# A change to a kernel

A Trainium2 kernel in raw Bass. Each change is traced through the code before it is run; then its result is given, and at the end why.

## The inputs

From the reference program:

~~~python
kernel_name = 'mk_adj_preln_d1_adj_512_c38185'
_drawn_inputs = setup_inputs
def setup_inputs(seed: int = 0):
    np.random.seed(seed)
    _w = jnp.asarray
    def _rec_inputs():
        import jax
        import jax.numpy as jnp
        _gk = jax.random.key(seed)
        x = -0.0005963 + 1.001 * jax.random.normal(jax.random.fold_in(_gk, 1), (6144, 512), jnp.float32)
        _w = (1.0 + jnp.arange(6144, dtype=jnp.float32)) ** -0.5
        _w = _w / _w.mean()
        _pij = jnp.clip(0.000651042 * _w[:, None] * _w[None, :], 0.0, 1.0)
        _a = jax.random.uniform(jax.random.fold_in(_gk, 2), (6144, 6144)) < _pij
        adj = _a.astype(jnp.int32)
        return x, adj
    x, adj = _rec_inputs()
    def _L0_gnn_setup():
        import jax, jax.numpy as jnp
        import numpy as np
        N = 6144
        IN_FEATS = 512
        OUT_FEATS = 64
        NHEADS = 8
        ALPHA = 0.2
        NEG_BIG = -9000000000000000.0
        key = jax.random.key(seed)
        k_x, k_adj, k_w, k_a1, k_a2 = jax.random.split(key, 5)
        x = jax.random.normal(k_x, (N, IN_FEATS), dtype=jnp.float32)
        adj = jax.random.randint(k_adj, (N, N), 0, 2, dtype=jnp.int32)
        gain = 1.414
        bw = gain * np.sqrt(6.0 / (IN_FEATS + OUT_FEATS))
        W = jax.random.uniform(k_w, (NHEADS, IN_FEATS, OUT_FEATS), jnp.float32, -bw, bw)
        ba = gain * np.sqrt(6.0 / (OUT_FEATS + 1))
        a1 = jax.random.uniform(k_a1, (NHEADS, OUT_FEATS), jnp.float32, -ba, ba)
        a2 = jax.random.uniform(k_a2, (NHEADS, OUT_FEATS), jnp.float32, -ba, ba)
        return {'x': x, 'adj': adj, 'W': W, 'a1': a1, 'a2': a2}
    _L0_gnn_all = _L0_gnn_setup()
    _L0_gnn_in = {k: v for k, v in _L0_gnn_all.items() if k in ('W', 'a1', 'a2', )}
    del _L0_gnn_all
    return {
        "x": x,
        "adj": adj,
        "L0_gnn_W": _L0_gnn_in["W"],
        "L0_gnn_a1": _L0_gnn_in["a1"],
        "L0_gnn_a2": _L0_gnn_in["a2"],
    }
def setup_inputs(seed=0):
    import zlib
    import numpy as np
    out = dict(_drawn_inputs(seed))
    spreads = {}
    factors = {}
    for name, (base, spread) in spreads.items():
        noise = np.random.default_rng([zlib.crc32(name.encode()), seed]).standard_normal(out[name].shape)
        drawn = base * np.exp(spread * noise) if base else spread * noise
        out[name] = jnp.asarray(drawn.astype(out[name].dtype))
    for name, factor in factors.items():
        out[name] = (out[name] * factor).astype(out[name].dtype)
    return out
~~~

## The kernel

This version passes the check below. Parts that the changes do not touch are left out, as marked.

~~~python
# ... lines 1 to 3 stand in the diff
F32 = mybir.dt.float32
BF16 = mybir.dt.bfloat16
I32 = mybir.dt.int32
ALU = mybir.AluOpType
ACT = mybir.ActivationFunctionType
AX = mybir.AxisListType
P = 128
N = 6144
D = 512
H = 8
F = 64
HF = H * F
TILES = N // P
KC = D // P
# ... lines 18 to 21 left out
FLAG_SPREAD = 60.0
STEP = 1 << 14
INFO = 2 + 2 * H
GROUP = 1024
# ... lines 26 to 32 stand in the diff
    marks = sorted(marks)
    kept = [0]
    for m in marks[1:]:
        if m - kept[-1] >= narrowest:
# ... lines 37 to 43 stand in the diff
        self.tile, self.lo, self.hi, self.slots = tile, lo, hi, slots
        self.direct, self.rest = blocks
        self.segments = [s for s in segments if lo <= s[0] < hi]
        self.kind, self.place, self.first, self.last = kind, place, first, last
# ... lines 48 to 52 left out
def make_visits():
    visits = []
    eighths = [128 * round(N * (k / 8) ** 2 / 128) for k in range(9)]
    fine = cuts(96, eighths)
# ... lines 57 to 63 stand in the diff
        visits.append(Visit(t, 0, N, middle, 24, edge_blocks(t), "B", t, True, True))
    wide = even_shares(4)
    for t in range(12, TILES):
        visits.append(Visit(t, 0, N, wide, 16, edge_blocks(t), "C", t - 12, True, True))
    return visits
VISITS = make_visits()
V = len(VISITS)
# ... lines 71 to 77 stand in the diff
class Unit:
    def __init__(self, parts, group):
        v = VISITS[parts[0]]
        self.parts, self.group, self.tile, self.kind, self.slots = parts, group, v.tile, v.kind, v.slots
        self.direct, self.rest, self.first, self.last = v.direct, v.rest, v.first, v.last
# ... lines 83 to 85 left out
def make_units():
    units, v, group = [], 0, 0
    while v < len(VISITS):
        a = VISITS[v]
        b = VISITS[v + 1] if v + 1 < len(VISITS) else a
# ... lines 91 to 100 left out
RESTS = max(u.rests for u in UNITS)
def broadcast_rows(ap, rows=P):
    return bass.AP(tensor=ap.tensor, offset=ap.offset, ap=[[0, rows]] + list(ap.ap))
def S1(sb):
    return sb["s12"][:, 0]
def S2(sb):
# ... lines 107 to 127 stand in the diff
        product = ctx.enter_context(nc.sbuf_tensor("product", [P, 2, 2, H, F], F32))
        w_loaded, a_loaded, ones_set = (ctx.enter_context(nc.semaphore(n)) for n in ("w_loaded", "a_loaded", "ones_set"))
        product_done, folded = (ctx.enter_context(nc.semaphore(n)) for n in ("product_done", "folded"))
        block = ctx.enter_context(nc.Block())
        @block.sync
        def _(sp):
            sp.dma_start(sb["x_rows"][:, 0], x[0:P]).then_inc(sb["x_loaded"][0], 16)
            sp.dma_start(a_rows[:, 0], broadcast_rows(a1)).then_inc(a_loaded, 16)
            sp.dma_start(a_rows[:, 1], broadcast_rows(a2)).then_inc(a_loaded, 16)
            for kc in range(KC):
                sp.dma_start(sb["W"][:, kc, :].rearrange("p (h f) -> p h f", h=H),
                             W[:, kc * P:(kc + 1) * P, :].rearrange("h p f -> p h f")).then_inc(w_loaded, 16)
# ... lines 140 to 146 stand in the diff
            pool.wait_ge(ones_set, 1)
            nc.gpsimd.affine_select(out=sb["ident"][:], in_=sb["ones"][:], compare_op=ALU.is_equal, fill=0.0,
# ... lines 149 to 157 stand in the diff
                dve.wait_ge(product_done, kc + 1)
                nc.vector.tensor_reduce(sb["Wa"][:, kc, :], product[:, kc % 2].rearrange("p a h f -> p (a h) f"),
                                        AX.X, ALU.add).then_inc(folded, 1)
            dve.wait_ge(a_loaded, 32)
            for kc in range(KC):
# ... lines 163 to 165 left out
                nc.vector.tensor_tensor(product[:, kc % 2], sb["W"][:, kc, :].rearrange("p (h f) -> p h f", h=H)
                                        .unsqueeze(1).to_broadcast([P, 2, H, F]), a_rows[:], ALU.mult).then_inc(product_done, 1)
# ... lines 168 to 170 left out
def project_and_scan(nc, sb, x, adj, table):
    of_tile = [[v for v in VISITS if v.tile == t] for t in range(TILES)]
    x_rows, adj_rows, x_loaded, adj_loaded = (sb[n] for n in ("x_rows", "adj_rows", "x_loaded", "adj_loaded"))
    HB = 3
    with ExitStack() as ctx:
        def buf(name, shape, dtype=F32):
            return ctx.enter_context(nc.sbuf_tensor(name, shape, dtype))
        def psum(name, shape):
            return ctx.enter_context(nc.psum_tensor(name, shape, F32))
        def sem(name):
            return ctx.enter_context(nc.semaphore(name))
        stats = buf("stats", [P, TILES, 6])
        both, gap = buf("both", [P, TILES, 3]), buf("gap", [P, TILES, 3])
        weight_of_gap, minus_half, eps = buf("weight_of_gap", [P, 1]), buf("minus_half", [P, 1]), buf("eps", [P, 1])
# ... lines 185 to 194 stand in the diff
        stats_done, moment_step, squares_done, std_done = sem("stats_done"), sem("moment_step"), sem("squares_done"), sem("std_done")
# ... lines 196 to 207 stand in the diff
        def _(sp):
            for t in range(TILES):
                if t >= 1:
                    sp.wait_ge(h_copied, t)
                    sp.dma_start(table[(t - 1) * P:t * P], h_rows[:, (t - 1) % HB]).then_inc(stored[(t - 1) % HB], 16)
                if t + XB < TILES:
# ... lines 214 to 222 stand in the diff
                sp.wait_ge(stored[u], 16 * (TILES // HB))
        @block.vector
        def _(dve):
            def moments(t):
                if t < TILES:
                    dve.wait_ge(x_loaded[t % XB], 16 * (t // XB + 1))
                    nc.vector.bn_stats(stats[:, t], x_rows[:, t % XB]).then_inc(stats_done, 1)
            def scale(t):
# ... lines 231 to 248 stand in the diff
                for v in shares:
                    steps = 2 * (v.slots // 8) - 1
# ... lines 251 to 258 stand in the diff
                        dve.wait_ge(cut_step, cut + n)
                    else:
                        dve.wait_ge(cands_ready, t)
                    if n % 2 == 0:
                        nc.vector.max(best, part).then_inc(cut_step, 1)
                    else:
                        nc.vector.match_replace(part, best, part, 0.0).then_inc(cut_step, 1)
                    return
            def steps_of(t):
# ... lines 268 to 284 stand in the diff
                cut = 0
                for which, v in enumerate(shares):
                    steps, u = 2 * (v.slots // 8) - 1, which % 2
                    width = 8 * len(v.segments)
                    dve.wait_ge(segments_done, ends[which])
                    begin, end = ends[which], ends[min(which + 1, len(shares) - 1)]
                    for n in range(steps):
                        r = n // 2
                        best = found[:, u, 8 * r:8 * r + 8]
                        if n:
                            dve.wait_ge(crowd_step, cut)
                        if n % 2 == 0:
                            nc.vector.max(best, cands[:, u, 0:width]).then_inc(crowd_step, 1)
                        else:
                            nc.vector.match_replace(cands[:, u, 0:width], best, cands[:, u, 0:width], -1.0).then_inc(crowd_step, 1)
# ... lines 300 to 303 left out
                    nc.vector.tensor_scalar(sb["info" + v.kind][:, v.place, 0:v.slots], found[:, u, 0:v.slots],
                                            -float(STEP), 0.0, ALU.add, ALU.max).then_inc(crowd_done, 1)
                    if which == 0:
                        moments(2)
                        scale(1)
            moments(0)
            moments(1)
# ... lines 311 to 341 stand in the diff
                    act.wait_ge(squares_done, t + 1)
                    nc.scalar.activation(std[:, t:t + 1], squares[:, t:t + 1], ACT.Sqrt, bias=eps[:], scale=1.0 / D).then_inc(std_done, 1)
            def norm(t):
                if t < TILES:
# ... lines 346 to 348 left out
                    nc.scalar.activation(normed[:, t % 2], x_rows[:, t % XB], ACT.Relu, bias=shift[:, t:t + 1],
                                         scale=rstd[:, t:t + 1]).then_inc(norm_done, 1)
# ... lines 351 to 364 left out
            deviation(0)
            norm(0)
            deviation(1)
# ... lines 368 to 378 stand in the diff
            def turn(t):
                if t < TILES:
                    pe.wait_ge(norm_done, t + 1)
# ... lines 382 to 400 left out
        def _(pool):
            nc.gpsimd.memset(weight_of_gap[:], D / 4.0).then_inc(consts_set, 1)
# ... lines 403 to 406 left out
            def spread(t):
# ... lines 408 to 410 left out
                nc.gpsimd.tensor_tensor(both[:, t], stats[:, t, 0:3], stats[:, t, 3:6], ALU.add).then_inc(moment_step, 1)
                nc.gpsimd.tensor_tensor(gap[:, t, 0:1], stats[:, t, 4:5], stats[:, t, 1:2], ALU.subtract).then_inc(moment_step, 1)
                pool.wait_ge(moment_step, 4 * t + 2)
                nc.gpsimd.tensor_tensor(gap[:, t, 1:2], gap[:, t, 0:1], gap[:, t, 0:1], ALU.mult).then_inc(moment_step, 1)
                pool.wait_ge(moment_step, 4 * t + 3)
                nc.gpsimd.tensor_tensor(gap[:, t, 2:3], gap[:, t, 1:2], weight_of_gap[:], ALU.mult).then_inc(moment_step, 1)
                pool.wait_ge(moment_step, 4 * t + 4)
                nc.gpsimd.tensor_tensor(squares[:, t:t + 1], both[:, t, 2:3], gap[:, t, 2:3], ALU.add).then_inc(squares_done, 1)
            def offset(t):
# ... lines 420 to 422 left out
                nc.gpsimd.tensor_tensor(scaled[:, t:t + 1], both[:, t, 1:2], rstd[:, t:t + 1], ALU.mult).then_inc(scaled_done, 1)
                pool.wait_ge(scaled_done, t + 1)
                nc.gpsimd.tensor_tensor(shift[:, t:t + 1], scaled[:, t:t + 1], minus_half[:], ALU.mult).then_inc(shift_done, 1)
            def add_up(t):
                pool.wait_ge(h_copied, t + 1)
# ... lines 428 to 459 stand in the diff
            for t in range(TILES):
                offset(t + 1)
                spread(t + 2)
# ... lines 463 to 469 stand in the diff
        def buf(name, shape, dtype=F32):
            return ctx.enter_context(nc.sbuf_tensor(name, shape, dtype))
        def sem(name):
            return ctx.enter_context(nc.semaphore(name))
        used = {kind: buf("used" + kind, [P, COUNT[kind], SLOTS[kind]]) for kind in "ABC"}
# ... lines 475 to 481 stand in the diff
        raw, bound = buf("raw", [P, TILES, H]), sb["bound"]
        flags, worst = buf("flags", [P, TILES + V + H]), buf("worst", [P, 1])
        mean_row, flag_f = buf("mean_row", [1, 2, TABLE]), buf("flag_f", [1, 1])
# ... lines 485 to 488 left out
        made, step, summed, stored = sem("made"), sem("step"), sem("summed"), sem("mean_stored")
        degrees_ready, extremes_ready = sem("degrees_ready"), sem("extremes_ready")
        worst_ready, mean_ready, filled = sem("worst_ready"), sem("mean_ready"), sem("filled")
# ... lines 492 to 501 left out
        def _(pool):
# ... lines 503 to 505 left out
            for v0, v1 in runs(lambda v: v.direct):
                ins = nc.gpsimd.memset(taken[:, v0:v1], float(VISITS[v0].direct))
            ins.then_inc(filled, 1)
            nc.gpsimd.affine_select(out=earlier[:], in_=sb["ones"][:], compare_op=ALU.is_gt, fill=0.0,
# ... lines 510 to 512 left out
        def _(dve):
            n = [0]
            def did(ins):
                n[0] += 1
                ins.then_inc(step, 1)
            def settle():
                dve.wait_ge(step, n[0])
            for kind in "ABC":
# ... lines 521 to 533 stand in the diff
            did(nc.vector.tensor_copy(in_slots[:, 2:TILES], degree[:, 10:V]))
            settle()
            did(nc.vector.tensor_scalar(listed[:], listed[:], 0.0, None, ALU.max))
            settle()
            dve.sem_inc(degrees_ready, 1)
            for v0, v1 in runs(lambda v: (v.kind, v.direct)):
                w = VISITS[v0]
                did(nc.vector.tensor_scalar(falling[:, v0:v1, 0:w.direct], sb["info" + w.kind][:, w.place:w.place + v1 - v0, 0:w.direct],
                                            -1.0, float(N + 1), ALU.mult, ALU.add))
            did(nc.vector.tensor_scalar(empty[:, 0:1], in_slots[:, 0:1], 0.0, None, ALU.is_equal))
            did(nc.vector.tensor_scalar(empty[:, 8:9], in_slots[:, 1:2], 0.0, None, ALU.is_equal))
            did(nc.vector.tensor_scalar(empty[:, 10:V], in_slots[:, 2:TILES], 0.0, None, ALU.is_equal))
# ... lines 546 to 574 left out
            for kind in "ABC":
                f, c, s = FIRST[kind], COUNT[kind], SLOTS[kind]
                info = sb["info" + kind]
                did(nc.vector.tensor_tensor(info[:, :, s:s + 1], psA[:, f:f + c].unsqueeze(2), taken[:, f:f + c].unsqueeze(2),
                                            ALU.subtract))
                did(nc.vector.tensor_copy(info[:, :, s + 1:s + 2], row_no[:].unsqueeze(2).to_broadcast([P, c, 1])))
                shares = {"A": [(0, 8, 0, 1)], "B": [(0, 2, 1, 1), (2, 12, 2, 10)], "C": [(0, 36, 12, 36)]}[kind]
                for p0, p1, t0, nt in shares:
                    for src, o in ((S1(sb), 2), (bound, 2 + H)):
                        part = src[:, t0:t0 + nt]
# ... lines 585 to 593 stand in the diff
            settle()
            did(nc.vector.tensor_reduce(worst[:], flags[:], AX.X, ALU.max))
            settle()
            dve.sem_inc(worst_ready, 1)
            dve.wait_ge(summed, 4)
            did(nc.vector.tensor_scalar(mean_row[:, 0, 0:HF], psC[0:1, 0:HF], 1.0 / N, None, ALU.mult))
            did(nc.vector.tensor_copy(mean_row[:, 0, HF:TABLE], bound8[0:1, 0:H]))
            did(nc.vector.memset(mean_row[:, 1, HF:TABLE], NEG_BIG))
# ... lines 602 to 604 left out
            did(nc.vector.tensor_scalar(flag_f[:], psA[0:1, 0:1], 0.0, None, ALU.is_gt))
# ... lines 606 to 608 left out
        def _(pe):
# ... lines 610 to 614 left out
            nc.tensor.matmul(psB[:, 0:V], sb["ones"][:], listed[:], start=True, stop=True).then_inc(summed, 1)
            pe.wait_ge(extremes_ready, 1)
            nc.tensor.matmul(psD[:, 0:2 * H], sb["ones"][0:H, :], ext[:], start=True, stop=True).then_inc(summed, 1)
            nc.tensor.matmul(psC[:, 0:HF], sb["ones"][:], sb["node_sum"][:], start=True, stop=True).then_inc(summed, 1)
            pe.wait_ge(worst_ready, 1)
            nc.tensor.matmul(psA[0:1, 0:1], worst[:], sb["ones"][:, 0:1], start=True, stop=True).then_inc(summed, 1)
        @block.sync
        def _(sp):
            sp.wait_ge(mean_ready, 1)
            sp.dma_start(table[N:N + 2].rearrange("(o r) d -> o r d", o=1), mean_row[:]).then_inc(stored, 16)
            sp.wait_ge(stored, 16)
def attend_edges(nc, sb, x, table, out):
    AHEAD, TURNS = 3, 4
    with ExitStack() as ctx:
        def buf(name, shape, dtype=F32):
            return ctx.enter_context(nc.sbuf_tensor(name, shape, dtype))
        def psum(name, shape):
            return ctx.enter_context(nc.psum_tensor(name, shape, F32))
        def sem(name):
            return ctx.enter_context(nc.semaphore(name))
# ... lines 635 to 638 left out
        slot, key = buf("slot", [P, RESTS]), buf("key", [P, RESTS])
# ... lines 640 to 649 left out
        gathered = [sem(f"gathered{u}") for u in range(AHEAD)]
        x_loaded, stored = ([sem(f"{n}{u}") for u in range(2)] for n in ("xe_loaded", "out_stored"))
        made = sem("counted")
        squared, owners, looked_up, facts_done = sem("squared"), sem("owners"), sem("looked_up"), sem("facts_done")
        front_step, columns, added_s, leaky, shifted = sem("front_step"), sem("columns"), sem("added_s"), sem("leaky"), sem("shifted")
        turned, weights, weighted, summed = sem("turned"), sem("weights"), sem("weighted"), sem("rows_summed")
        weights_kept = sem("weights_kept")
        below_done, agg_done, grown_done, finished = sem("below_done"), sem("agg_done"), sem("grown_done"), sem("finished")
        recips, kept_done = sem("recips"), sem("kept_done")
# ... lines 659 to 677 left out
        def _(pool):
# ... lines 679 to 695 left out
        def _(sp):
# ... lines 697 to 711 left out
        def _(act):
# ... lines 713 to 729 left out
            def grow(g):
                w = GROUPED[g]
                act.wait_ge(agg_done, g + 1)
                nc.scalar.activation(below[:, 0:w.n], agg[:, g % 2, 0:w.n], ACT.Relu, scale=-1.0).then_inc(below_done, 1)
                act.wait_ge(below_done, g + 1)
                nc.scalar.activation(grown[:, g % 2, 0:w.n], below[:, 0:w.n], ACT.Exp, scale=-1.0).then_inc(grown_done, 1)
# ... lines 736 to 755 left out
        def _(dve):
# ... lines 757 to 768 left out
            def front(u):
# ... lines 770 to 776 left out
                nc.vector.tensor_tensor(slot[:, 0:q].rearrange("p (a r) -> p a r", a=w.n),
                                        list_no[:, 0:w.rest].unsqueeze(1).to_broadcast([P, w.n, w.rest]),
                                        rows[:, :, s].rearrange("p (a r) -> p a r", a=w.n), ALU.subtract).then_inc(front_step, 1)
                dve.wait_ge(front_step, 4 * u + 1)
                nc.vector.tensor_tensor(pick, edge_no[:, 0:s].unsqueeze(1).to_broadcast([P, q, s]),
                                        slot[:, 0:q].unsqueeze(2).to_broadcast([P, q, s]), ALU.is_equal).then_inc(front_step, 1)
                dve.wait_ge(front_step, 4 * u + 2)
                nc.vector.tensor_tensor(pick, pick, rows[:, :, 0:s], ALU.mult).then_inc(front_step, 1)
                dve.wait_ge(front_step, 4 * u + 3)
                nc.vector.tensor_reduce(key[:, 0:q], pick, AX.X, ALU.add).then_inc(front_step, 1)
# ... lines 787 to 789 left out
                nc.vector.tensor_scalar(column[:, u % AHEAD, 0:q], key[:, 0:q], -1.0, float(N + 1), ALU.mult, ALU.add).then_inc(columns, 1)
# ... lines 791 to 801 left out
            def score_edges(u):
# ... lines 803 to 806 left out
                nc.vector.tensor_tensor(by_part(score[:, 0, 0:d], w), by_part(nodes[:, k, 0:d, HF:TABLE], w), of_parts(S1(sb), w),
                                        ALU.add).then_inc(added_s, 1)
                nc.vector.tensor_tensor(score[:, 0, d:b], nodes[:, k, d:b, HF:TABLE], rows[:, :, s + 2:s + 2 + H],
                                        ALU.add).then_inc(added_s, 1)
                dve.wait_ge(added_s, 2 * u + 2)
                nc.vector.scalar_tensor_tensor(score[:, 1, 0:b], score[:, 0, 0:b], ALPHA, score[:, 0, 0:b],
                                               ALU.mult, ALU.max).then_inc(leaky, 1)
# ... lines 814 to 816 left out
                nc.vector.tensor_tensor(by_part(score[:, 2, 0:d], w), by_part(score[:, 1, 0:d], w), of_parts(sb["bound"], w),
                                        ALU.subtract).then_inc(shifted, 1)
                nc.vector.tensor_tensor(score[:, 2, d:b], score[:, 1, d:b], rows[:, :, s + 2 + H:s + INFO],
                                        ALU.subtract).then_inc(shifted, 1)
            def weigh(u):
# ... lines 822 to 825 left out
                for lo, hi in ((0, w.directs), (w.directs, w.blocks)):
                    nc.vector.tensor_tensor(by_head(weighted_h, u % 2, lo, hi), by_head(nodes, u % AHEAD, lo, hi),
                                            psW[:, lo:hi].unsqueeze(3).to_broadcast([P, hi - lo, H, F]),
                                            ALU.mult).then_inc(weighted, 1)
            def normalise(g):
# ... lines 831 to 837 left out
                nc.vector.tensor_tensor(by_head(agg, o, 0, w.n), by_head(psO, o, 0, w.n),
                                        recip[:, 0:w.n * H].rearrange("p (a h) -> p a h", h=H).unsqueeze(3).to_broadcast([P, w.n, H, F]),
                                        ALU.mult).then_inc(agg_done, 1)
                dve.wait_ge(agg_done, g + 1)
                dve.wait_ge(x_loaded[o], 16 * (g // 2 + 1))
                nc.vector.scalar_tensor_tensor(kept[:, o, 0:w.n], agg[:, o, 0:w.n], 0.0, x_part[:, o, 0:w.n],
                                               ALU.max, ALU.add).then_inc(kept_done, 1)
            def finish(g):
# ... lines 846 to 850 left out
                nc.vector.scalar_tensor_tensor(result[:, o, 0:w.n], grown[:, o, 0:w.n], -1.0, kept[:, o, 0:w.n],
                                               ALU.add, ALU.add).then_inc(finished, 1)
# ... lines 853 to 873 left out
        def _(pe):
# ... lines 875 to 912 left out
def lay_out_s2(nc, sb, s2_rows):
    BATCH = 4
    with ExitStack() as ctx:
# ... lines 916 to 924 left out
        def _(pe):
# ... lines 926 to 932 left out
        def _(dve):
# ... lines 934 to 937 left out
        def _(act):
# ... lines 939 to 942 left out
        def _(sp):
# ... lines 944 to 948 left out
        def _(pool):
# ... lines 950 to 953 left out
def dense_attention(nc, sb, x, adj, table, s2_rows, out):
# ... lines 955 to 957 left out
    with ExitStack() as ctx:
        s2b = ctx.enter_context(nc.sbuf_tensor([P, PAIR, N], F32))
        h_pair = ctx.enter_context(nc.sbuf_tensor([P, TILES, PAIR * F], F32))
        adj_rows = ctx.enter_context(nc.sbuf_tensor([P, N], I32))
# ... lines 962 to 965 left out
        rowsum = ctx.enter_context(nc.sbuf_tensor([P, PAIR], F32))
# ... lines 967 to 972 left out
        sem = lambda name: ctx.enter_context(nc.semaphore(name))
        pair_loaded, adj_loaded, x_loaded = sem("pair_loaded"), sem("adj_loaded"), sem("x_loaded")
        barred_done, scores_done = sem("barred_done"), sem("scores_done")
        max_part, max_done = sem("max_part"), sem("max_done")
        leaky_done, probs_done = sem("leaky_done"), sem("probs_done")
        transposed, probsT_done, summed_bank = sem("transposed"), sem("probsT_done"), sem("summed_bank")
        fin_part, fin_neg, fin_exp, fin_done = sem("fin_part"), sem("fin_neg"), sem("fin_exp"), sem("fin_done")
        stored = sem("stored")
# ... lines 981 to 983 left out
        def _(sp):
            sp.sem_inc(stored, 16)
            with sp.Fori(0, PAIRS) as g:
# ... lines 987 to 991 left out
                with sp.Fori(0, TILES) as t:
                    step = g * TILES + t
                    sp.wait_ge(barred_done, step + 1)
                    sp.dma_start(adj_rows[:], adjt[bass.ds(t, 1)][0]).then_inc(adj_loaded, 16)
# ... lines 996 to 1003 left out
        def _(dve):
            for ahead in (fin_done, barred_done, scores_done, fin_neg):
                dve.sem_inc(ahead, 1)
            with dve.Fori(0, PAIRS) as g:
                with dve.Fori(0, TILES) as t:
                    step = g * TILES + t
                    dve.wait_ge(pair_loaded, 48 * g + 48)
                    dve.wait_ge(adj_loaded, 16 * step + 16)
                    dve.wait_ge(scores_done, 2 * step + 1)
                    nc.vector.tensor_scalar(barred[:], adj_rows[:], 0.0, NEG_BIG, ALU.is_le, ALU.mult).then_inc(barred_done, 1)
                    dve.wait_ge(barred_done, step + 2)
                    dve.wait_ge(summed_bank, 2 * BANKS * step + 1)
                    for u in range(PAIR):
                        s1 = S1(sb)[:, bass.ds(t, 1), bass.ds(g * PAIR + u, 1)].rearrange("p a b -> p (a b)")
                        nc.vector.scalar_tensor_tensor(probs[:, u], barred[:], s1, s2b[:, u], ALU.add, ALU.add).then_inc(scores_done, 1)
                        dve.wait_ge(scores_done, 2 * step + u + 2)
                        nc.vector.scalar_tensor_tensor(probs[:, u], probs[:, u], ALPHA, probs[:, u],
                                                       ALU.mult, ALU.max).then_inc(leaky_done, 1)
                        dve.wait_ge(leaky_done, 2 * step + u + 1)
                        nc.vector.tensor_reduce(small[:, u, 0:1], probs[:, u], AX.X, ALU.max).then_inc(max_part, 1)
                        dve.wait_ge(max_part, 2 * step + u + 1)
                        nc.vector.tensor_scalar(rowmax[:, u:u + 1], small[:, u, 0:1], -1.0, None, ALU.mult).then_inc(max_done, 1)
# ... lines 1026 to 1037 left out
                    for u in range(PAIR):
                        nc.vector.tensor_scalar(fin[:, 0, u * F:(u + 1) * F], psO[:, u, 0:F], recip[:, u:u + 1], None,
                                                ALU.mult).then_inc(fin_part, 1)
# ... lines 1041 to 1043 left out
                    nc.vector.scalar_tensor_tensor(fin[:, 3], fin[:, 0], 0.0, x_part[:], ALU.max, ALU.add).then_inc(fin_neg, 1)
                    dve.wait_ge(fin_neg, 2 * step + 3)
                    dve.wait_ge(fin_exp, step + 1)
                    nc.vector.scalar_tensor_tensor(fin[:, 3], fin[:, 2], -1.0, fin[:, 3], ALU.add, ALU.add).then_inc(fin_done, 1)
        @block.scalar
        def _(act):
            with act.Fori(0, PAIRS) as g:
                with act.Fori(0, TILES) as t:
                    step = g * TILES + t
                    for u in range(PAIR):
                        act.wait_ge(max_done, 2 * step + u + 1)
                        nc.scalar.activation(probs[:, u], probs[:, u], ACT.Exp, bias=rowmax[:, u:u + 1],
                                             accum_out=rowsum[:, u:u + 1]).then_inc(probs_done, 1)
# ... lines 1057 to 1059 left out
        def _(pe):
# ... lines 1061 to 1090 left out
def build(nc, x, adj, W, a1, a2, out):
    table = nc.dram_tensor("table", (N + 2, TABLE), F32).ap()
    s2_rows = nc.dram_tensor("s2_rows", (H, N), F32).ap()
    with ExitStack() as ctx:
        def buf(name, shape, dtype=F32):
            return ctx.enter_context(nc.sbuf_tensor(name, shape, dtype))
        sb = {name: buf(name, shape) for name, shape in (("ident", [P, P]), ("ones", [P, P]),
                                                         ("s12", [P, 2, TILES, H]))}
        sb["flag"] = buf("flag", [1, 1], I32)
        with ExitStack() as edges:
            def tmp(name, shape, dtype=F32):
# ... lines 1102 to 1108 stand in the diff
            tmp("bound", [P, TILES, H])
# ... lines 1110 to 1120 stand in the diff
                project_and_scan(nc, sb, x, adj, table)
            plan(nc, sb, table)
            attend_edges(nc, sb, x, table, out)
        flag = nc.values_load(sb["flag"][0:1, 0:1], min_val=0, max_val=1, skip_runtime_bounds_check_because="a comparison wrote it")
        with nc.If(flag > 0):
            lay_out_s2(nc, sb, s2_rows)
            dense_attention(nc, sb, x, adj, table, s2_rows, out)
_INS = ['x', 'adj', 'L0_gnn_W', 'L0_gnn_a1', 'L0_gnn_a2']
_OUTS = [((6144, 512), 'float32')]
def kernel(**inputs):
    import numpy as _np
    import concourse.bacc as _bacc
# ... lines 1133 to 1147 left out
~~~

## The check

Each version is built for the chip and then run in the instruction-level simulator with its race detector on. The run must end, and the outputs must be finite and agree with the reference within bounds. A version can fail by a data race, a semaphore race, a deadlock, NaN or inf, wrong values, a read of memory that it has not written, or a refusal by the build. The simulator fills memory that was never written with NaN and refuses most reads of bytes that still belong to an earlier tile.

## Change 1, to the kernel above

~~~diff
--- before.py
+++ after.py
@@ -1,3 +1,4 @@
+import math
 import concourse.bass as bass
 from concourse import mybir
 from contextlib import ExitStack
@@ -26,7 +27,8 @@
 GROUPS = N // GROUP
 XB = 4
 AB = 3
-SENTINELS = 8
+PACK = 4
+WORDS = N // PACK
 def cuts(shares, inside=(), narrowest=8):
     marks = {0, N} | set(range(0, N, 512)) | set(inside)
     marks |= {narrowest * round(N * (k / shares) ** 2 / narrowest) for k in range(1, shares)}
@@ -37,7 +39,9 @@
             kept.append(m)
     return list(zip(kept[:-1], kept[1:]))
 def even_shares(shares):
-    marks = [N * k * k // (shares * shares) for k in range(shares + 1)]
+    def edges(w):
+        return sum(math.sqrt(b * WORDS + w) - math.sqrt(b * WORDS) for b in range(PACK))
+    marks = [0] + [min(range(WORDS + 1), key=lambda w: abs(edges(w) - edges(WORDS) * k / shares)) for k in range(1, shares)] + [WORDS]
     return list(zip(marks[:-1], marks[1:]))
 class Visit:
     def __init__(self, tile, lo, hi, segments, slots, blocks, kind, place, first, last):
@@ -57,7 +61,7 @@
     for k in range(8):
         visits.append(Visit(0, eighths[k], eighths[k + 1], fine, 40, (1, 3), "A", k, k == 0, k == 7))
     half = even_shares(16)
-    for k, (lo, hi) in enumerate(((0, 1536), (1536, N))):
+    for k, (lo, hi) in enumerate(((0, WORDS), (WORDS, N))):
         visits.append(Visit(1, lo, hi, half, 24, (4, 3), "B", k, k == 0, k == 1))
     middle = even_shares(8)
     for t in range(2, 12):
@@ -71,7 +75,7 @@
 SLOTS = {"A": 40, "B": 24, "C": 16}
 COUNT = {"A": 8, "B": 12, "C": 36}
 FIRST = {"A": 0, "B": 8, "C": 20}
-SEGMENTS = max(len(v.segments) for v in VISITS)
+SEGMENTS = max(len(v.segments) for v in VISITS if v.tile == 0)
 LAYOUTS = {1: even_shares(16), 2: even_shares(8), 12: even_shares(4)}
 DIRECT = max(v.direct for v in VISITS)
 WIDEST = 10
@@ -107,21 +111,6 @@
     return sb["s12"][:, 1]
 def layout_of(t):
     return max(k for k in LAYOUTS if k <= t)
-def placed(t):
-    return [(lo + SENTINELS * s, hi + SENTINELS * s) for s, (lo, hi) in enumerate(LAYOUTS[layout_of(t)])]
-def width_of(t):
-    return N + SENTINELS * len(LAYOUTS[layout_of(t)]) if t else N
-def load_adj(sp, sb, adj, t):
-    u = t % AB
-    if t == 0:
-        sp.dma_start(sb["adj_rows"][:, u, 0:N], adj[0:P]).then_inc(sb["adj_loaded"][u], 16)
-        return
-    for (lo, hi), (a, b) in zip(LAYOUTS[layout_of(t)], placed(t)):
-        sp.dma_start(sb["adj_rows"][:, u, a:b], adj[t * P:(t + 1) * P, lo:hi]).then_inc(sb["adj_loaded"][u], 16)
-def adj_landed(t):
-    return 16 * sum(len(LAYOUTS[layout_of(s)]) if s else 1 for s in range(t % AB, t + 1, AB))
-def fresh_layout(t):
-    return t >= 1 and (t < AB or t == AB or layout_of(t - AB) != layout_of(t))
 def setup(nc, sb, x, adj, W, a1, a2):
     with ExitStack() as ctx:
         a_rows = ctx.enter_context(nc.sbuf_tensor("a_rows", [P, 2, H, F], F32))
@@ -140,7 +129,7 @@
             for u in range(1, XB):
                 sp.dma_start(sb["x_rows"][:, u], x[u * P:(u + 1) * P]).then_inc(sb["x_loaded"][u], 16)
             for t in range(AB):
-                load_adj(sp, sb, adj, t)
+                sp.dma_start(sb["adj_rows"][:, t], adj[t * P:(t + 1) * P]).then_inc(sb["adj_loaded"][t], 16)
         @block.gpsimd
         def _(pool):
             nc.gpsimd.memset(sb["ones"][:], 1.0).then_inc(ones_set, 1)
@@ -149,9 +138,9 @@
                                     base=0, pattern=[[-1, P]], channel_multiplier=1)
             nc.gpsimd.iota(sb["digits"][:], [[-1, N]], base=N + 1, channel_multiplier=0, allow_small_or_imprecise_dtypes=True)
             for t, segments in LAYOUTS.items():
-                for s, (lo, hi) in enumerate(segments):
-                    nc.gpsimd.memset(sb["lens"][t][:, 8 * s:8 * s + 8], float(hi - lo))
-                    nc.gpsimd.memset(sb["bases"][t][:, 8 * s:8 * s + 8], float(N + 1 - lo))
+                for b in range(PACK):
+                    for n, (lo, hi) in enumerate(segments):
+                        nc.gpsimd.memset(sb["bases"][t][:, b, 8 * n:8 * n + 8], float(N + 1 - lo - b * WORDS))
         @block.vector
         def _(dve):
             def fold(kc):
@@ -185,10 +174,12 @@
         squares, std, rstd, scaled, shift = (buf(n, [P, TILES]) for n in ("squares", "std", "rstd", "scaled", "shift"))
         normed, normedT, h_rows = buf("normed", [P, 2, D]), buf("normedT", [P, 2, KC, P]), buf("h_rows", [P, HB, TABLE])
         keys = buf("keys", [P, N])
-        positive = buf("positive", [P, N + 16 * SENTINELS], BF16)
-        places = buf("places", [P, 2, 128], mybir.dt.uint32)
-        place, inside, falling = (buf(n, [P, 2, 128]) for n in ("place", "inside", "falling"))
-        cands = buf("cands", [P, 2, SEGMENTS * 8])
+        packed = buf("packed", [P, 2, WORDS], I32)
+        best = buf("best_words", [P, 2, 128])
+        places, found_words = buf("places", [P, 2, 128], mybir.dt.uint32), buf("found_words", [P, 2, 128], I32)
+        place = buf("place", [P, 2, 128])
+        there, falling = buf("there", [P, PACK * 128]), buf("falling", [P, PACK * 128])
+        cands = buf("cands", [P, 2, PACK * 128])
         found = buf("found", [P, 2, max(SLOTS.values())])
         psT, psH, psS = psum("psT", [P, 2, KC, P]), psum("psH", [P, 2, HF]), psum("psS", [P, 2, 512])
         stored = [sem(f"stored{u}") for u in range(HB)]
@@ -196,12 +187,10 @@
         rstd_done, scaled_done, shift_done, norm_done = sem("rstd_done"), sem("scaled_done"), sem("shift_done"), sem("norm_done")
         transposed, normedT_done, projected = sem("transposed"), sem("normedT_done"), sem("projected")
         h_copied, added, consts_set = sem("h_copied"), sem("added"), sem("consts_set")
-        sentinels_set, searched, checked = sem("sentinels_set"), sem("searched"), sem("checked")
+        keyed, best_found, searched, checked = sem("keyed"), sem("best_found"), sem("searched"), sem("checked")
         tested, cands_ready, cut_step = sem("tested"), sem("cands_ready"), sem("cut_step")
         segments_done, crowd_step, crowd_done = sem("segments_done"), sem("crowd_step"), sem("crowd_done")
         block = ctx.enter_context(nc.Block())
-        def sentinel_writes(t):
-            return sum(fresh_layout(s) for s in range(1, t + 1))
         def cut_count(t):
             return sum(2 * (v.slots // 8) - 1 for v in VISITS if 1 <= v.tile < t)
         @block.sync
@@ -214,9 +203,10 @@
                     sp.wait_ge(norm_done, t + 1)
                     sp.dma_start(x_rows[:, t % XB], x[(t + XB) * P:(t + XB + 1) * P]).then_inc(x_loaded[t % XB], 16)
                 if t + AB < TILES:
-                    sp.wait_ge(searched, t + 1)
+                    if t == 0:
+                        sp.wait_ge(keyed, 1)
                     sp.wait_ge(checked, t + 1)
-                    load_adj(sp, sb, adj, t + AB)
+                    sp.dma_start(adj_rows[:, t % AB], adj[(t + AB) * P:(t + AB + 1) * P]).then_inc(adj_loaded[t % AB], 16)
             sp.wait_ge(h_copied, TILES)
             sp.dma_start(table[(TILES - 1) * P:TILES * P], h_rows[:, (TILES - 1) % HB]).then_inc(stored[(TILES - 1) % HB], 16)
             for u in range(HB):
@@ -231,18 +221,20 @@
                 if t < TILES:
                     dve.wait_ge(std_done, t + 1)
                     nc.vector.reciprocal(rstd[:, t:t + 1], std[:, t:t + 1]).then_inc(rstd_done, 1)
-            def search(t, lo, hi):
-                u, where = t % AB, placed(t)
-                if lo == 0:
-                    dve.wait_ge(adj_loaded[u], adj_landed(t))
-                    dve.wait_ge(sentinels_set, sentinel_writes(t))
-                    if t >= 3:
-                        dve.wait_ge(cands_ready, t - 2)
-                for s in range(lo, hi):
-                    a, b = where[s]
-                    ins = nc.vector.max_index(places[:, t % 2, 8 * s:8 * s + 8], sb["ones"][:, 0:8],
-                                              adj_rows[:, u, a:b + SENTINELS])
-                if hi == len(where):
+            def segments_of(t):
+                return LAYOUTS[layout_of(t)]
+            def greatest(t):
+                dve.wait_ge(checked, t + 1)
+                if t >= 3:
+                    dve.wait_ge(cands_ready, t - 2)
+                for n, (lo, hi) in enumerate(segments_of(t)):
+                    ins = nc.vector.max(best[:, t % 2, 8 * n:8 * n + 8], packed[:, t % 2, lo:hi])
+                ins.then_inc(best_found, 1)
+            def search(t, n):
+                lo, hi = segments_of(t)[n]
+                dve.wait_ge(best_found, t)
+                ins = nc.vector.max_index(places[:, t % 2, 8 * n:8 * n + 8], best[:, t % 2, 8 * n:8 * n + 8], packed[:, t % 2, lo:hi])
+                if n == len(segments_of(t)) - 1:
                     ins.then_inc(searched, 1)
             def rank(t, n):
                 shares, cut = of_tile[t], cut_count(t)
@@ -251,8 +243,7 @@
                     if n >= steps:
                         n, cut = n - steps, cut + steps
                         continue
-                    first = 8 * next(s for s, seg in enumerate(LAYOUTS[layout_of(t)]) if seg[0] == v.lo)
-                    part = cands[:, t % 2, first:first + 8 * len(v.segments)]
+                    part = cands[:, t % 2, v.lo // WORDS * 8 * len(segments_of(t)):v.hi // WORDS * 8 * len(segments_of(t))]
                     r = n // 2
                     best = sb["info" + v.kind][:, v.place, 8 * r:8 * r + 8]
                     if n:
@@ -268,17 +259,17 @@
                 return sum(2 * (v.slots // 8) - 1 for v in of_tile[t])
             def crowded():
                 shares = of_tile[0]
-                dve.wait_ge(adj_loaded[0], adj_landed(0))
+                dve.wait_ge(adj_loaded[0], 16)
                 for g in range(GROUPS):
                     cols = slice(g * GROUP, (g + 1) * GROUP)
                     ins = nc.vector.scalar_tensor_tensor(keys[:, cols], adj_rows[:, 0, cols], float(STEP), sb["digits"][:, cols],
                                                          ALU.mult, ALU.add)
-                ins.then_inc(searched, 1)
+                ins.then_inc(keyed, 1)
                 searches = [(which, j, lo, hi) for which, v in enumerate(shares) for j, (lo, hi) in enumerate(v.segments)]
                 ends = [sum(len(v.segments) for v in shares[:which + 1]) for which in range(len(shares))]
                 def longest(n):
                     which, j, lo, hi = searches[n]
-                    dve.wait_ge(searched, 1)
+                    dve.wait_ge(keyed, 1)
                     nc.vector.max(cands[:, which % 2, 8 * j:8 * j + 8], keys[:, lo:hi]).then_inc(segments_done, 1)
                 for n in range(ends[0]):
                     longest(n)
@@ -311,31 +302,33 @@
             scale(0)
             crowded()
             for t in range(1, TILES):
-                segments = len(LAYOUTS[layout_of(t)])
+                segments = len(segments_of(t))
                 moments(t + 2)
-                search(t, 0, segments // 2)
+                greatest(t)
                 scale(t + 1)
                 done, left = 0, steps_of(t - 1) if t > 1 else 0
-                for s in range(segments // 2, segments):
-                    search(t, s, s + 1)
-                    upto = left * (s + 1 - segments // 2) // (segments - segments // 2)
-                    for n in range(done, upto):
-                        rank(t - 1, n)
+                for n in range(segments):
+                    search(t, n)
+                    upto = left * (n + 1) // segments
+                    for m in range(done, upto):
+                        rank(t - 1, m)
                     done = upto
             for n in range(steps_of(TILES - 1)):
                 rank(TILES - 1, n)
         @block.scalar
         def _(act):
-            def check(t, half):
-                u, w = t % AB, width_of(t)
-                if half == 0:
-                    act.wait_ge(adj_loaded[u], adj_landed(t))
-                    act.wait_ge(sentinels_set, sentinel_writes(t))
-                    if t >= 1:
-                        act.wait_ge(checked, t)
-                cols = slice(0, w // 2) if half == 0 else slice(w // 2, w)
-                ins = nc.scalar.activation(positive[:, cols], adj_rows[:, u, cols], ACT.Relu, accum_out=sb["sums"][:, t, half:half + 1])
-                if half:
+            def pack(t, b):
+                u = t % AB
+                if b == 0:
+                    act.wait_ge(adj_loaded[u], 16 * (t // AB + 1))
+                    if t >= 3:
+                        act.wait_ge(searched, t - 2)
+                    if t == 2:
+                        act.wait_ge(checked, 1)
+                into = packed[:, t % 2].bitcast(mybir.dt.uint8).rearrange("p (w b) -> p b w", b=PACK)[:, b]
+                ins = nc.scalar.activation(into, adj_rows[:, u, b * WORDS:(b + 1) * WORDS], ACT.Relu, scale=4.0 if b == 0 else 1.0,
+                                           accum_out=sb["sums"][:, t, b:b + 1])
+                if b == PACK - 1:
                     ins.then_inc(checked, 1)
             def deviation(t):
                 if t < TILES:
@@ -368,11 +361,13 @@
             for t in range(TILES):
                 turned(t)
                 norm(t + 1)
-                check(t, 0)
+                pack(t, 0)
+                pack(t, 1)
                 if t >= 1:
                     h_out(t - 1)
                 deviation(t + 2)
-                check(t, 1)
+                pack(t, 2)
+                pack(t, 3)
             h_out(TILES - 1)
         @block.tensor
         def _(pe):
@@ -428,32 +423,25 @@
                 if t >= 1:
                     pool.wait_ge(added, t)
                 nc.gpsimd.tensor_tensor(sb["node_sum"][:], sb["node_sum"][:], h_rows[:, t % HB, 0:HF], ALU.add).then_inc(added, 1)
-            def sentinels(t):
-                if t < TILES and fresh_layout(t):
-                    if t >= AB:
-                        pool.wait_ge(searched, t - AB + 1)
-                        pool.wait_ge(checked, t - AB + 1)
-                    for _, b in placed(t):
-                        ins = nc.gpsimd.memset(adj_rows[:, t % AB, b:b + SENTINELS], 1)
-                    ins.then_inc(sentinels_set, 1)
             def candidates(t):
                 u, k = t % 2, layout_of(t)
                 w = 8 * len(LAYOUTS[k])
-                pool.wait_ge(searched, t + 1)
+                pool.wait_ge(searched, t)
                 if t >= 3:
                     pool.wait_ge(cut_step, cut_count(t - 1))
-                nc.gpsimd.tensor_copy(place[:, u, 0:w], places[:, u, 0:w]).then_inc(tested, 1)
-                pool.wait_ge(tested, 4 * t - 3)
-                nc.gpsimd.tensor_tensor(inside[:, u, 0:w], sb["lens"][k][:], place[:, u, 0:w], ALU.subtract).then_inc(tested, 1)
-                nc.gpsimd.tensor_tensor(falling[:, u, 0:w], sb["bases"][k][:], place[:, u, 0:w], ALU.subtract).then_inc(tested, 1)
-                pool.wait_ge(tested, 4 * t - 1)
-                nc.gpsimd.tensor_scalar(inside[:, u, 0:w], inside[:, u, 0:w], 0.0, None, ALU.is_gt).then_inc(tested, 1)
-                pool.wait_ge(tested, 4 * t)
                 if t <= 2:
                     pool.wait_ge(crowd_done, 8)
-                nc.gpsimd.tensor_tensor(cands[:, u, 0:w], inside[:, u, 0:w], falling[:, u, 0:w], ALU.mult).then_inc(cands_ready, 1)
-            for t in range(1, AB):
-                sentinels(t)
+                def by_byte(array):
+                    return array[:, 0:PACK * w].rearrange("p (b w) -> p b w", b=PACK)
+                nc.gpsimd.tensor_copy(found_words[:, u, 0:w], best[:, u, 0:w]).then_inc(tested, 1)
+                nc.gpsimd.tensor_copy(place[:, u, 0:w], places[:, u, 0:w]).then_inc(tested, 1)
+                pool.wait_ge(tested, 4 * t - 2)
+                nc.gpsimd.tensor_scalar(by_byte(there), found_words[:, u, 0:w].bitcast(mybir.dt.uint8).rearrange("p (w b) -> p b w", b=PACK),
+                                        0.0, None, ALU.is_gt).then_inc(tested, 1)
+                nc.gpsimd.tensor_tensor(by_byte(falling), sb["bases"][k][:], place[:, u, 0:w].unsqueeze(1).to_broadcast([P, PACK, w]),
+                                        ALU.subtract).then_inc(tested, 1)
+                pool.wait_ge(tested, 4 * t)
+                nc.gpsimd.tensor_tensor(cands[:, u, 0:PACK * w], there[:, 0:PACK * w], falling[:, 0:PACK * w], ALU.mult).then_inc(cands_ready, 1)
             spread(0)
             offset(0)
             spread(1)
@@ -463,7 +451,6 @@
                 if t >= 1:
                     add_up(t - 1)
                     candidates(t)
-                sentinels(t + AB)
             add_up(TILES - 1)
 def plan(nc, sb, table):
     with ExitStack() as ctx:
@@ -475,7 +462,7 @@
         degree, half = buf("degree", [P, V]), buf("half", [P, V])
         taken, listed, empty = buf("taken", [P, V]), buf("listed", [P, V]), buf("empty", [P, V])
         falling = buf("falling_col", [P, V, DIRECT])
-        in_slots, in_rows = buf("in_slots", [P, TILES]), buf("in_rows", [P, TILES])
+        in_slots, last_rows, in_rows = (buf(n, [P, TILES]) for n in ("in_slots", "last_rows", "in_rows"))
         earlier, row_no = buf("earlier", [P, P]), buf("row_no", [P, 1])
         most, hi_lo, ext = buf("most", [P, 2 * H]), buf("hi_lo", [H, 2]), buf("ext", [H, 2 * H])
         bound8, spread = buf("bound8", [P, 2 * H]), buf("spread", [P, H])
@@ -521,13 +508,14 @@
                 did(nc.vector.tensor_scalar(used[kind][:], sb["info" + kind][:, :, 0:SLOTS[kind]], 0.0, None, ALU.is_gt))
             did(nc.vector.tensor_reduce(most[:, 0:H], S2(sb).rearrange("p t h -> p h t"), AX.X, ALU.max))
             did(nc.vector.tensor_reduce(most[:, H:2 * H], S2(sb).rearrange("p t h -> p h t"), AX.X, ALU.min))
-            did(nc.vector.tensor_reduce(in_rows[:], sb["sums"][:], AX.X, ALU.add))
+            did(nc.vector.tensor_reduce(last_rows[:], sb["sums"][:, :, 1:PACK], AX.X, ALU.add))
             settle()
             for kind in "ABC":
                 f, c = FIRST[kind], COUNT[kind]
                 did(nc.vector.tensor_reduce(degree[:, f:f + c], used[kind][:], AX.X, ALU.add))
             settle()
             dve.wait_ge(filled, 1)
+            did(nc.vector.scalar_tensor_tensor(in_rows[:], sb["sums"][:, :, 0], 0.25, last_rows[:], ALU.mult, ALU.add))
             did(nc.vector.tensor_tensor(listed[:], degree[:], taken[:], ALU.subtract))
             did(nc.vector.tensor_reduce(in_slots[:, 0:1], degree[:, 0:8], AX.X, ALU.add))
             did(nc.vector.tensor_reduce(in_slots[:, 1:2], degree[:, 8:10], AX.X, ALU.add))
@@ -585,9 +573,7 @@
                         if nt != p1 - p0:
                             part = part.to_broadcast([P, p1 - p0, H])
                         did(nc.vector.tensor_copy(info[:, p0:p1, s + o:s + o + H], part))
-            for t0, t1 in ((0, 1), (1, 2), (2, 12), (12, TILES)):
-                did(nc.vector.scalar_tensor_tensor(flags[:, t0:t1], in_rows[:, t0:t1], float(N - width_of(t0)), in_slots[:, t0:t1],
-                                                   ALU.add, ALU.not_equal))
+            did(nc.vector.tensor_tensor(flags[:, 0:TILES], in_rows[:], in_slots[:], ALU.not_equal))
             for v0, v1 in runs(lambda v: v.rest):
                 did(nc.vector.tensor_scalar(flags[:, TILES + v0:TILES + v1], psB[:, v0:v1], float(P * VISITS[v0].rest), None, ALU.is_gt))
             did(nc.vector.tensor_scalar(flags[:, TILES + V:], spread[:], FLAG_SPREAD, None, ALU.is_gt))
@@ -1102,7 +1088,7 @@
                 sb[name] = edges.enter_context(nc.sbuf_tensor(name, shape, dtype))
             for kind in "ABC":
                 tmp("info" + kind, [P, COUNT[kind], SLOTS[kind] + INFO])
-            tmp("sums", [P, TILES, 2])
+            tmp("sums", [P, TILES, PACK])
             tmp("neg_centre", [P, V])
             tmp("half_sq", [P, V])
             tmp("node_sum", [P, HF])
@@ -1110,11 +1096,10 @@
             tmp("column", [P, V, DIRECT], mybir.dt.uint32)
             with ExitStack() as scan:
                 for name, shape, dtype in (("W", [P, KC, HF], F32), ("Wa", [P, KC, 2 * H], F32),
-                                           ("x_rows", [P, XB, D], F32), ("adj_rows", [P, AB, N + 16 * SENTINELS], I32),
+                                           ("x_rows", [P, XB, D], F32), ("adj_rows", [P, AB, N], I32),
                                            ("digits", [P, N], F32)):
                     sb[name] = scan.enter_context(nc.sbuf_tensor("sb_" + name, shape, dtype))
-                sb["lens"] = {t: scan.enter_context(nc.sbuf_tensor(f"lens{t}", [P, 8 * len(s)], F32)) for t, s in LAYOUTS.items()}
-                sb["bases"] = {t: scan.enter_context(nc.sbuf_tensor(f"bases{t}", [P, 8 * len(s)], F32)) for t, s in LAYOUTS.items()}
+                sb["bases"] = {t: scan.enter_context(nc.sbuf_tensor(f"bases{t}", [P, PACK, 8 * len(s)], F32)) for t, s in LAYOUTS.items()}
                 sb["x_loaded"] = [scan.enter_context(nc.semaphore(f"x_loaded{u}")) for u in range(XB)]
                 sb["adj_loaded"] = [scan.enter_context(nc.semaphore(f"adj_loaded{u}")) for u in range(AB)]
                 setup(nc, sb, x, adj, W, a1, a2)
~~~

### Trace

1. The diff, in order.
- `import math`. `SENTINELS` goes; `PACK = 4` and `WORDS = 1536` come in. `even_shares` now cuts 0..1536.
- Tile 1's split becomes `WORDS`. `SEGMENTS` counts tile 0 only.
- The sentinel and placement helpers go. Each adj tile loads in one DMA.
- `lens` goes; `bases` becomes [P, 4, 8n].
- `positive` and `inside` give way to `packed`, `best`, `found_words`, `there`; `falling` becomes [P, 512] and `cands` [P, 2, 512].
- New semaphores are `keyed` and `best_found`; `sentinels_set` goes.
- SP waits on `keyed` once and on `checked`.
- DVE: `greatest(t)`, then `scale(t + 1)`, then `search(t, n)`. `rank` slices by byte.
- ACT: `pack(t, 0..3)` replaces `check`.
- Pool: `candidates` is rewritten and `sentinels` removed.
- `plan`: `last_rows`, and `in_rows` from four sums. `adj_rows` narrows.

2. Word values. Byte 0 holds 0 or 4 (`scale=4.0 if b == 0`), the others 0 or 1. The largest word is 0x01010104 = 16843012, above 2^24. Does fp32 hold it? Every word is a multiple of 4, and spacing from 2^24 to 2^25 is 2, so it is exact. Integer operands becoming fp32 on VectorE, exact only below 2^24 in general, is what the Trainium skill's VectorE page states; the factor 4 handles it.

3. Layout. The first of 16 shares ends where sqrt(w) plus the small terms is about 78.4/16 = 4.9, near w = 19, so a segment has at least 8 words. Tile 1: `best` needs 8*16 = 128 columns and has 128; `cands` uses 4*128 = 512. Its visits take 0:128 and 128:512. Tile 2 uses 256, tile 12 uses 128. `bases` minus place gives N+1-column. Unset bytes give 0 through `there`. These agree.

4. Space per partition. Persistent and edge buffers come to about 19.0 KB. W, Wa, x_rows, adj_rows (73728), digits (24576) and bases (3584) add 118528. The project stage adds about 67.2 KB: keys 24576, the packing group 24576, h_rows 6240, normed and normedT 8192, and small ones. The total is near 205 KB decimal against about 212,800 usable bytes. That leaves more than 5 KiB.

5. Adj slot reuse. Loading t+3 needs `checked >= t+1`, and `keyed` for t = 0. DVE reads adj_rows only in `crowded`, whose last write of `keys` increments `keyed`. `adj_loaded` gets 16 per load and ACT waits for `16 * (t // AB + 1)`. The slots are covered.

6. Packed slots. pack(2) writes slot 0 after `checked >= 1`; pack(3) writes slot 1 after `searched >= 1`, that is, after tile 1's last max_index; pack(47) waits for `searched >= 45`. The four byte writes inside a tile touch disjoint bytes.

7. Pool counts. `tested` rises by 4 per tile. At t = 1 the waits are 2 and 4; at t = 47 they are 186 and 188. `there` and `falling` are single-buffered: the next tile's writes follow a wait on copies issued after the previous multiply on the same FIFO queue, and the operands are same-partition. `cands` reuse at t = 3 waits for `cut_count(2)`, tile 1's steps.

8. Now the new wait on DVE: `greatest(t)` begins with `dve.wait_ge(checked, t + 1)`. Formerly DVE's search waited on adj loads, sentinels and an older `cands_ready`, never on `checked`. Does ACT's path to `checked` depend on anything DVE issues later?

9. DVE's queue at t = 1: `moments(3)`, `greatest(1)` (needs `checked >= 2`), `scale(2)`. Before the loop it has issued `scale(0)` and, in `crowded`, `moments(2)` and `scale(1)`. rstd[:, 2] is written only by `nc.vector.reciprocal(rstd[:, t:t + 1], ...)` inside `scale(2)`, which stands behind `greatest(1)`.

10. ACT's queue. Iteration 0 is turned(0), norm(1), pack(0, 0..1), deviation(2), pack(0, 2..3). norm(1) needs `scale(1)`, issued in `crowded` with no dependence on `checked`. After pack(0, 3), `checked` = 1. Iteration 1 is turned(1), norm(2), pack(1, 0..1), h_out(0), deviation(3), pack(1, 2..3). `checked` becomes 2 only at pack(1, 3), behind norm(2).

11. norm(2) reads `bias=shift[:, t:t + 1]` and `scale=rstd[:, t:t + 1]` at t = 2. Its wait lines are left out. shift[:, 2] comes from Pool's `offset(2)`, which multiplies by rstd[:, 2]. So shift[:, 2] cannot be produced correctly before `scale(2)`. A kernel that passed must order these reads after the writes, through `rstd_done` and `shift_done`.

12. The circle is: DVE `greatest(1)` waits for pack(1, 3); pack(1, 3) is queued behind ACT norm(2); norm(2) waits for shift[:, 2]; Pool's offset(2) waits for rstd[:, 2]; `scale(2)` is queued behind `greatest(1)`. The Trainium skill's PSUM page calls ScalarE and VectorE queues strict FIFO, so neither engine can pass its blocked instruction.

13. Could `scale(2)` have been issued earlier? `scale(t + 1)` appears once per loop trip after `greatest(t)`, and crowded's printed call is `scale(1)` at `which == 0`. Since `scale(0)`, `scale(1)` and the loop already give each tile one reciprocal, no printed call places the third earlier. In the old code the same `scale(2)` followed only the first half of search(1), free of `checked`, so ACT got through.

14. The remaining places. `last_rows` is settled before `in_rows` is formed, and 0.25 restores the byte 0 count. `nc.vector.max` reads int32 and writes F32; the Trainium skill does not say it is refused, and max_index already took int32 adj rows.

15. Weighing: data layout, ranges, slot reuse and space hold. The wait moved ahead of `scale(t + 1)` closes a cycle over DVE, ACT and Pool at t = 1 on every schedule, before any output is produced. The forecast is a hang with `checked` at 1 and DVE waiting for 2.

Verdict before the run: it deadlocks (chance of passing: 4 in 100).

### Result

The version deadlocked.

~~~text
DeadlockException: Deadlock detected!
simulate(): machine quiescent with 25 timeline(s) still parked — deadlock:
  core 0 I-2241: parked on SemWait { wait: SyncWait { sync_type: semaphore, id: 121, ant_name: Some("shift_done"), wait_mode: sem_ge_imm, wait_value: Some(3), wait_reg: None }, receive_overhead_ns: 4 }
  core 0 I-227: parked on SemWait { wait: SyncWait { sync_type: semaphore, id: 126, ant_name: Some("h_copied"), wait_mode: sem_ge_imm, wait_value: Some(1), wait_reg: None }, receive_overhead_ns: 0 }
  core 0 I-3191: parked on SemWait { wait: SyncWait { sync_type: semaphore, id: 122, ant_name: Some("norm_done"), wait_mode: sem_ge_imm, wait_value: Some(3), wait_reg: None }, receive_overhead_ns: 12 }
  core 0 I-3978: parked on SemWait { wait: SyncWait { sync_type: semaphore, id: 119, ant_name: Some("rstd_done"), wait_mode: sem_ge_imm, wait_value: Some(3), wait_reg: None }, receive_overhead_ns: 35 }
[cut]
~~~

## Trying a fix

Step 12 found this circle. The message's `rstd_done` 3 is likely `offset(2)`, `shift_done` 3 likely ACT's `norm(2)`, and `norm_done` 3 and `h_copied` 1 consumers behind it; DVE's own park is cut. The reciprocal of `scale(t + 1)` must precede `greatest(t)`'s wait on `checked`.

~~~diff
--- before.py
+++ after.py
@@ -305,6 +305,6 @@
                 segments = len(segments_of(t))
                 moments(t + 2)
+                scale(t + 1)
                 greatest(t)
-                scale(t + 1)
                 done, left = 0, steps_of(t - 1) if t > 1 else 0
                 for n in range(segments):
~~~

`scale(t + 1)` needs only `std_done` t + 2, from `deviation(t + 1)` in ACT's previous iteration, fed by `moments(t + 1)` and Pool's `spread(t + 1)`. ACT then passes `norm(t + 1)` and its packs, so `checked` reaches t + 1. Counts and space are unchanged. The risk is a fault the hang hid: the byte writes into `packed`, the int32 `max` with F32 output, or single-buffered `there` and `falling` on Pool. The slot waits look sound, so passing is likelier. Chance of passing: 80 in 100.

The patched version passed the check.

The run confirms the swap in the simulator and shows no second fault behind the hang; the patched version was not run on a chip. It cures the fault and gives up no part of the change. The wait on `std_done` that now stands ahead of `greatest(t)` asks for nothing new: `deviation(t + 1)` already stands ahead of `pack(t, 3)` on the scalar queue, so `greatest(t)` waited for it anyway. `crowded` has no wait on `checked`, so no second place needs mending.

## Why change 1 failed

The deciding rule comes from the code's waits together with the Trainium skill's PSUM page, which calls the ScalarE, VectorE and GpSimdE queues strict FIFO: an instruction behind a blocked wait cannot release it. Before the change the vector queue had no wait on `checked`, so the reciprocal always went out. A chip would hang as well, because no timing satisfies the waits (not run).

The trace in hindsight. The forecast was right. Steps 9 to 12 decided it and hold. Recounted and holding: 16843012 for the largest word, 3584 and 118528 bytes, 24576 for the packing group, and Pool waits 2, 4, 186 and 188.

Step 11 rested on left-out wait lines and inferred them from the data flow; the message agrees, with parked waits on `shift_done` and `rstd_done`. Step 14 left open whether `nc.vector.max` may read int32; the patched version keeps that line and passed, which settles it for this check only. The trace named no second fault, and the run of the patched version showed none.

To carry over. When a change adds a wait on another engine's progress to a strict FIFO queue, list what that queue issues after the wait and check whether the awaited engine needs any of it first, also through a third engine.
